# A change to a kernel

A Trainium2 kernel in raw Bass. Each change is traced through the code before it is run; then its result is given, and at the end why.

## The inputs

From the reference program:

~~~python
kernel_name = 'mk_seq_preln_d1_jaxref_r4_ad0c8f'
~~~

The reference program's inputs, by name, type and shape:

~~~text
L0_attn_x: float32 [4, 1024, 512]
L0_attn_W_xproj: float32 [96, 512]
L0_attn_W_dt: float32 [512, 64]
L0_attn_b_dt: float32 [512]
L0_attn_A_log: float32 [512, 16]
L0_attn_D_param: float32 [512]
L0_ffn_w_fc: float32 [2048, 512]
L0_ffn_w_proj: float32 [512, 2048]
~~~

## The kernel

This version passes the check below. Parts that the changes do not touch are left out, as marked.

~~~python
from contextlib import ExitStack
import concourse.bass as bass
from concourse import mybir
ALU = mybir.AluOpType
ACT = mybir.ActivationFunctionType
AX = mybir.AxisListType
F32 = mybir.dt.float32
F16 = mybir.dt.float16
P = 128
LN_EPS = 1e-5
BIT_EPS = 1e-6
QB = 128.0
def build(nc, x, wx_t, wdt_t, b_dt, a_log, d_param, w_pieces, out):
    B, L, D = x.shape
    NS = a_log.shape[2]
    R = wdt_t.shape[0]
    WP, _, F = w_pieces.shape
    ND = D // P
    CH = 512
    NT = CH // P
    HALVES = L // CH
    STEPS = NS * ND
    FC = F // P
    NB = F // 512
    TILES = B * L // P
    XRING = 4
    BS = 3
    CG = 4
    BEHIND = 3
    LAG = 5
    DVE_ADD, DVE_STATS, DVE_U, DVE_W, DVE_E, DVE_LN, DVE_SKIP = 3, [0, 1, 2, 4], 8, 12, 34, 44, 53
    SOFT_AT = [DVE_E + k for k in (0, 1, 2, 2, 3, 4, 4, 5, 6, 6, 7, 8)] + [DVE_LN + k for k in range(4)]
    POOL_RSTD, POOL_DU = 6, 47
    PE_SKIP, PE_U, PE_DC, PE_B, PE_Z, PE_DU = 3, [10, 12, 14, 16], [17, 19, 21, 23], 28, [29, 32, 34, 36], [51, 53, 55, 57]
    ACT_LN = 45
    xc = x.rearrange("b l d -> (b l) d").rearrange("(c a p) d -> p c a d", p=P, a=NT)
    oc = out.rearrange("b l d -> (b l) d").rearrange("(i p) d -> p i d", p=P)
    x1_dram = nc.dram_tensor("x1_dram", (B * L, D), F32).ap()
    x1c = x1_dram.rearrange("(c a p) d -> p c a d", p=P, a=NT)
    x1i = x1_dram.rearrange("(i p) d -> p i d", p=P)
    c_dram = nc.dram_tensor("c_dram", (B * HALVES, NS, CH), F32).ap()
    with ExitStack() as ctx:
        def sb(name, shape, dt=F32):
            return ctx.enter_context(nc.sbuf_tensor(name, shape, dt))
        def ps(name, shape, dt=F32):
            return ctx.enter_context(nc.psum_tensor(name, shape, dt))
        def sem(name):
            return ctx.enter_context(nc.semaphore(name))
        ident = sb("ident", [P, P])
        ones = sb("ones", [P, P])
        wx = sb("wx", [P, ND, R + 2 * NS])
        wdt = sb("wdt", [R, D])
        bdt = sb("bdt", [P, ND])
        dpar = sb("dpar", [P, ND])
        neg_a = sb("neg_a", [P, ND, NS])
        w = sb("w", [P, WP, F], F16)
        wsum = sb("wsum", [P, WP])
        gam = sb("gam", [P, 2])
        thr = sb("thr", [P, WP])
        nthr = sb("nthr", [P, WP])
        mhalf = sb("mhalf", [P, 4])
        ln_eps = sb("ln_eps", [P, 4])
        bit_eps = sb("bit_eps", [P, 1])
        inv_f = sb("inv_f", [P, 1])
        gsum = sb("gsum", [P, 2])
        spare = sb("spare", [P, 1])
        xa = sb("xa", [P, NT, D])
        xb = sb("xb", [P, NT, D])
        s1 = sb("s1", [P, NT * D])
        raw = sb("raw", [P, F])
        ut = sb("ut", [P, ND, CH])
        delta = sb("delta", [P, 2, ND, CH])
        dut = sb("dut", [P, 2, NT, D])
        s2 = [dut[:, k].rearrange("p a d -> p (a d)") for k in range(2)]
        dc = sb("dc", [P, CH])
        bt = sb("bt", [P, 2, NT, NS])
        bs = sb("bs", [P, BS, NT, D])
        da = sb("da", [P, 4, CH])
        hh = sb("hh", [P, 4, CH])
        pp = sb("pp", [P, 4, CH])
        hst = sb("hst", [P, STEPS])
        st6 = sb("st6", [P, NT, 6])
        mv = sb("mv", [P, NT, 2])
        rs = sb("rs", [P, NT])
        cb = sb("cb", [P, CG, NS // CG * CH])
        y = ps("y", [P, NT, 512])
        dbu = ps("dbu", [P, 2, 512])
        aux = ps("aux", [P, 2, 512])
        w_in = sem("w_in")
        xa_in = sem("xa_in")
        xb_in = sem("xb_in")
        sum_in = [sem(f"sum_in{k}") for k in range(WP)]
        raw_in = sem("raw_in")
# ... lines 94 to 101 left out
        mv_ready = sem("mv_ready")
        bn_ready = sem("bn_ready")
        ve_ready = sem("ve_ready")
        rs_ready = sem("rs_ready")
        u_ready = sem("u_ready")
        aux_full = sem("aux_full")
        aux_free = sem("aux_free")
        c_stored = sem("c_stored")
        cb_in = [sem(f"cb_in{k}") for k in range(CG)]
        z_ready = sem("z_ready")
        ud_ready = sem("ud_ready")
        e_ready = sem("e_ready")
        l_ready = sem("l_ready")
        dchain = sem("dchain")
        du_ready = sem("du_ready")
        skip_done = sem("skip_done")
        bs_ready = sem("bs_ready")
        btr_done = sem("btr_done")
        exp_ready = sem("exp_ready")
        scan_done = sem("scan_done")
        prod_done = sem("prod_done")
        rtr_done = sem("rtr_done")
        x1_added = sem("x1_added")
        x1_out = sem("x1_out")
        state_saved = sem("state_saved")
        AUXN = 14
        BTR0, SCAN0, PROD0, RTR0, AUX0 = 8, 4, 4, 4, 2
        assert HALVES == 2
        LAST = B * HALVES - 1
        def is_first(c):
            return isinstance(c, int) and c == 0
        def has_next(c):
            return not (isinstance(c, int) and c == LAST)
        def carry_wait(value):
            if not isinstance(value, int):
                nc.vector.tensor_copy(spare[:, :], ones[:, 0:1])
        def chunks(eng, chunk):
            chunk(0, 0, 0)
            with eng.Fori(0, B - 1) as b:
                chunk(b * HALVES + 1, 1, b)
                chunk(b * HALVES + 2, 0, b + 1)
            chunk(LAST, 1, B - 1)
        with nc.Block() as block:
            @block.sync
            def _(sp):
                sp.dma_start(xa[:, :, :], xc[:, 0]).then_inc(xa_in, 16)
                sp.dma_start(wx[:, :, :], wx_t.rearrange("(a p) e -> p a e", p=P)).then_inc(w_in, 16)
                sp.dma_start(wdt[:, :], wdt_t).then_inc(w_in, 16)
                sp.dma_start(bdt[:, :], b_dt).then_inc(w_in, 16)
                sp.dma_start(dpar[:, :], d_param).then_inc(w_in, 16)
                sp.dma_start(neg_a[:, :, :], a_log).then_inc(w_in, 16)
                for k in range(WP):
                    if k >= CG:
                        sp.wait_ge(abs_done[0], k - CG + 1)
                    sp.dma_start(cb[:, k % CG, :], w_pieces[k]).then_inc(sum_in[k], 16)
                sp.dma_start(xb[:, :, :], xc[:, 0]).then_inc(xb_in, 16)
                sp.wait_ge(u_ready, 1)
                sp.dma_start(xa[:, :, :], xc[:, 1]).then_inc(xa_in, 16)
                def store_c(c):
                    sp.wait_ge(aux_free, c * AUXN + (AUX0 + 5))
                    sp.dma_start(c_dram[bass.ds(c, 1)].rearrange("o n t -> (o n) t"), dc[R:R + NS, :]).then_inc(c_stored, 16)
                    sp.wait_ge(c_stored, c * 16 + 16)
                def spread_c(c, g):
                    rows = c_dram[bass.ds(c, 1), g * (NS // CG):(g + 1) * (NS // CG), :]
                    sp.dma_start(cb[:, g, :], rows.rearrange("o n t -> (o n t)").partition_broadcast(P)).then_inc(cb_in[g], 16)
                store_c(0)
                sp.wait_ge(abs_done[1], WP - CG)
                for g in range(CG):
                    spread_c(0, g)
                def batch(b, more):
                    for h in range(HALVES):
                        c = b * HALVES + h
                        nxt = h + 1 < HALVES or more
                        sp.wait_ge(tern_done, c * NT + NT)
                        sp.dma_start(raw[:, :], w_pieces[bass.ds(c, 1)].rearrange("o p f -> (o p) f")).then_inc(raw_in, 16)
                        if more:
                            sp.wait_ge(u_ready, c + 2)
                            sp.dma_start(xa[:, :, :], xc[:, bass.ds(c + 2, 1)]).then_inc(xa_in, 16)
                        if nxt:
                            store_c(c + 1)
                            for g in range(CG):
                                sp.wait_ge(prod_done, c * STEPS + (PROD0 + (g + 1) * STEPS // CG))
                                spread_c(c + 1, g)
                        sp.wait_ge(x1_added, c * NT + 2 * NT)
                        sp.dma_start(x1c[:, bass.ds(c, 1)], xb[:, :, :]).then_inc(x1_out, 16)
                        if nxt:
                            sp.wait_ge(x1_out, c * 16 + 16)
                            sp.dma_start(xb[:, :, :], xc[:, bass.ds(c + 1, 1)]).then_inc(xb_in, 16)
                with sp.Fori(0, B - 1) as b:
                    batch(b, True)
                batch(B - 1, False)
                sp.wait_ge(x1_out, 16 * B * HALVES)
            @block.gpsimd
            def _(pool):
                nc.gpsimd.memset(ident[:, :], 0.0).then_inc(id_ready, 1)
                nc.gpsimd.memset(ones[:, :], 1.0).then_inc(id_ready, 1)
                nc.gpsimd.memset(dc[:, :], 0.0).then_inc(id_ready, 1)
                nc.gpsimd.memset(mhalf[:, :], -0.5).then_inc(const_ready, 1)
                nc.gpsimd.memset(ln_eps[:, :], LN_EPS).then_inc(const_ready, 1)
                nc.gpsimd.memset(bit_eps[:, :], BIT_EPS).then_inc(const_ready, 1)
                nc.gpsimd.memset(inv_f[:, :], 1.0 / F).then_inc(const_ready, 1)
                pool.wait_ge(id_ready, 3)
                nc.gpsimd.affine_select(out=ident[:, :], in_=ident[:, :], compare_op=ALU.not_equal, fill=1.0,
                                        base=0, pattern=[[-1, P]], channel_multiplier=1).then_inc(id_ready, 1)
                pool.wait_ge(const_ready, 4)
                def rstd(c):
                    pool.wait_ge(mv_ready, c + 1)
                    nc.gpsimd.tensor_tensor(rs[:, :], mv[:, :, 1], ln_eps[:, :], ALU.add).then_inc(ve_ready, 1)
                    pool.wait_ge(ve_ready, c + 1)
                    nc.gpsimd.tensor_tensor(rs[:, :], rs[:, :], mhalf[:, :], ALU.pow).then_inc(rs_ready, 1)
                def du(c, h, a):
                    pool.wait_ge(dchain, c * 16 + (13 + a))
                    nc.gpsimd.tensor_tensor(s1[:, a * CH:(a + 1) * CH], delta[:, h, a], ut[:, a], ALU.mult).then_inc(du_ready, 1)
                rstd(0)
                for a in range(ND):
                    du(0, 0, a)
                pool.sem_inc(prod_done, PROD0)
                def chunk(c, h, b):
                    nxt = has_next(c)
                    for s in range(STEPS):
                        if nxt and s == POOL_RSTD:
                            rstd(c + 1)
                        if nxt and POOL_DU <= s < POOL_DU + ND:
                            du(c + 1, 1 - h, s - POOL_DU)
                        n = s // ND
                        per = NS // CG
                        if s % (ND * per) == 0:
                            pool.wait_ge(cb_in[n // per], c * 16 + 16)
                        pool.wait_ge(scan_done, c * STEPS + (SCAN0 + s + 1))
                        pool.wait_ge(rtr_done, c * STEPS + (s + 1))
                        nc.gpsimd.tensor_tensor(pp[:, s % 4], hh[:, s % 4], cb[:, n // per, n % per * CH:(n % per + 1) * CH],
                                                ALU.mult).then_inc(prod_done, 1)
                chunks(pool, chunk)
            @block.scalar
            def _(act):
                def magnitudes(k):
                    act.wait_ge(sum_in[k], 16)
                    nc.scalar.activation(w[:, k], cb[:, k % CG, :], ACT.Abs, accum_out=wsum[:, k:k + 1]).then_inc(abs_done[1], 1)
                def evac_ut(c, a):
                    act.wait_ge(skip_done, c + 1)
                    act.wait_ge(aux_full, c * AUXN + (a + 1))
                    nc.scalar.activation(ut[:, a], aux[:, a % 2], ACT.Copy).then_inc(aux_free, 1)
                def evac_dc(c):
                    act.wait_ge(aux_full, c * AUXN + 5)
                    if not isinstance(c, int) or c > 0:
                        act.wait_ge(c_stored, c * 16)
                    nc.scalar.activation(dc[0:R + 2 * NS, :], aux[0:R + 2 * NS, 0], ACT.Copy).then_inc(aux_free, 1)
                def evac_bt(c, h):
                    act.wait_ge(aux_full, c * AUXN + 6)
                    nc.scalar.activation(bt[:, h], aux[:, 1].rearrange("p (a n) -> p a n", a=NT)[:, :, R + NS:R + 2 * NS],
                                         ACT.Copy).then_inc(aux_free, 1)
                def evac_z(c, h, a):
                    act.wait_ge(aux_full, c * AUXN + (7 + a))
                    nc.scalar.activation(delta[:, h, a], aux[:, a % 2], ACT.Identity, bias=bdt[:, a:a + 1]).then_inc(z_ready, 1)
                    nc.scalar.activation(s2[h][:, a * CH:(a + 1) * CH], aux[:, a % 2], ACT.Abs,
                                         bias=bdt[:, a:a + 1]).then_inc(aux_free, 1)
                def exp_z(c, h, a):
                    act.wait_ge(aux_free, c * AUXN + (AUX0 + 7 + a))
                    nc.scalar.activation(s1[:, a * CH:(a + 1) * CH], s2[h][:, a * CH:(a + 1) * CH], ACT.Exp,
                                         scale=-1.0).then_inc(e_ready, 1)
                def log_z(c):
                    act.wait_ge(dchain, c * 16 + 11)
                    nc.scalar.activation(s1[:, :], s1[:, :], ACT.Ln, bias=1.0).then_inc(l_ready, 1)
                def scale_b(h, n, t):
                    i = nc.scalar.activation(bs[:, n % BS, t], dut[:, h, t], ACT.Copy, scale=bt[:, h, t, n:n + 1])
                    if t == NT - 1:
                        i.then_inc(bs_ready, 1)
                def evac_dut(c, h, t):
                    act.wait_ge(aux_full, c * AUXN + (11 + t))
                    nc.scalar.activation(dut[:, h, t], aux[:, t % 2], ACT.Copy).then_inc(aux_free, 1)
                act.sem_inc(aux_free, AUX0)
                for a in range(ND):
                    evac_ut(0, a)
                evac_dc(0)
                evac_bt(0, 0)
                for a in range(ND):
                    evac_z(0, 0, a)
                for a in range(ND):
                    exp_z(0, 0, a)
                log_z(0)
                act.wait_ge(w_in, 5 * 16)
                nc.scalar.activation(neg_a[:, :, :], neg_a[:, :, :], ACT.Exp).then_inc(prep, 1)
                for k in range(CG, WP):
                    magnitudes(k)
                for t in range(NT):
                    evac_dut(0, 0, t)
                def chunk(c, h, b):
                    nxt = has_next(c)
                    act.wait_ge(aux_free, c * AUXN + (AUX0 + AUXN))
                    for s in range(STEPS):
                        n, a = divmod(s, ND)
                        if nxt:
                            k = s - LAG
                            if k in PE_U:
                                evac_ut(c + 1, PE_U.index(k))
                            if k == PE_DC[-1]:
                                evac_dc(c + 1)
                            if k == PE_B:
                                evac_bt(c + 1, 1 - h)
                            if k in PE_Z:
                                evac_z(c + 1, 1 - h, PE_Z.index(k))
                            if k - 1 in PE_Z:
                                exp_z(c + 1, 1 - h, PE_Z.index(k - 1))
                            if s == ACT_LN:
                                log_z(c + 1)
                            if k in PE_DU:
                                evac_dut(c + 1, 1 - h, PE_DU.index(k))
                        if s == 0:
                            act.wait_ge(btr_done, c * STEPS + BTR0)
                            for t in range(NT):
                                scale_b(h, 0, t)
                        act.wait_ge(scan_done, c * STEPS + (s + 1))
                        nc.scalar.activation(da[:, s % 4], delta[:, h, a], ACT.Exp,
                                             scale=neg_a[:, a, n:n + 1]).then_inc(exp_ready, 1)
                        if n + 1 < NS:
                            if a == 0:
                                act.wait_ge(btr_done, c * STEPS + (s + BTR0 - 4))
                            scale_b(h, n + 1, a)
                    if nxt:
                        for k in PE_DU:
                            if k + LAG >= STEPS:
                                evac_dut(c + 1, 1 - h, PE_DU.index(k))
                act.wait_ge(prep, 2)
                chunks(act, chunk)
            @block.tensor
            def _(pe):
                pe.sem_inc(rtr_done, RTR0)
                pe.sem_inc(btr_done, BTR0)
                pe.sem_inc(skip_done, 1)
                pe.wait_ge(id_ready, 4)
                def make_ut(c, a):
                    pe.wait_ge(u_ready, c + 1)
                    pe.wait_ge(aux_free, c * AUXN + (a + 1))
                    for t in range(NT):
                        i = nc.tensor.transpose(aux[:, a % 2, t * P:(t + 1) * P],
                                                s1[:, t * D + a * P:t * D + (a + 1) * P], ident[:, :])
                    i.then_inc(aux_full, 1)
                def make_dc(c, a):
                    if a == 0:
                        pe.wait_ge(aux_free, c * AUXN + (AUX0 + 3))
                    if a == ND - 1:
                        pe.wait_ge(aux_free, c * AUXN + (AUX0 + 4))
                    i = nc.tensor.matmul(aux[0:R + 2 * NS, 0], wx[:, a], ut[:, a], start=(a == 0), stop=(a == ND - 1))
                    if a == ND - 1:
                        i.then_inc(aux_full, 1)
                def make_bt(c):
                    pe.wait_ge(aux_free, c * AUXN + (AUX0 + 5))
                    for t in range(NT):
                        i = nc.tensor.transpose(aux[:, 1, t * P:(t + 1) * P], dc[:, t * P:(t + 1) * P], ident[:, :])
                    i.then_inc(aux_full, 1)
                def make_z(c, a):
                    pe.wait_ge(aux_free, c * AUXN + (7 + a))
                    nc.tensor.matmul(aux[:, a % 2], wdt[:, a * P:(a + 1) * P], dc[0:R, :],
                                     start=True, stop=True).then_inc(aux_full, 1)
                def make_dut(c, t):
                    pe.wait_ge(du_ready, c * ND + ND)
                    pe.wait_ge(aux_free, c * AUXN + (11 + t))
                    for a in range(ND):
                        i = nc.tensor.transpose(aux[:, t % 2, a * P:(a + 1) * P],
                                                s1[:, a * CH + t * P:a * CH + (t + 1) * P], ident[:, :])
                    i.then_inc(aux_full, 1)
                for a in range(ND):
                    make_ut(0, a)
                pe.wait_ge(w_in, 5 * 16)
                for a in range(ND):
                    make_dc(0, a)
                make_bt(0)
                for a in range(ND):
                    make_z(0, a)
                for t in range(NT):
                    make_dut(0, t)
                pe.wait_ge(abs_done[0], CG)
                pe.wait_ge(abs_done[1], WP - CG)
                nc.tensor.matmul(y[:, 0, 0:WP], ones[:, :], wsum[:, :], start=True, stop=True).then_inc(gam_psum, 1)
                pe.wait_ge(prep, 2)
                pe.wait_ge(gam_ready, 1)
                def chunk(c, h, b):
                    nxt = has_next(c)
                    def spread_b(s):
                        n, a = divmod(s, ND)
                        pe.wait_ge(bs_ready, c * NS + (n + 1))
                        pe.wait_ge(scan_done, c * STEPS + (SCAN0 + s - 1))
                        for t in range(NT):
                            i = nc.tensor.transpose(dbu[:, s % 2, t * P:(t + 1) * P],
                                                    bs[:, n % BS, t, a * P:(a + 1) * P], ident[:, :])
                        i.then_inc(btr_done, 1)
                    def skip():
                        pe.wait_ge(ud_ready, c * ND + ND)
                        for t in range(NT):
                            pe.wait_ge(x1_added, c * NT + (t + 1))
                            for a in range(ND):
                                i = nc.tensor.matmul(y[:, t, a * P:(a + 1) * P], ut[:, a, t * P:(t + 1) * P],
                                                     ident[:, :], is_transpose=True, start=(a == 0), stop=False,
                                                     skip_group_check=True)
                        i.then_inc(skip_done, 1)
                    def gather(c, s):
                        n, a = divmod(s, ND)
                        pe.wait_ge(prod_done, c * STEPS + (PROD0 + s + 1))
                        for t in range(NT):
                            i = nc.tensor.matmul(y[:, t, a * P:(a + 1) * P], pp[:, s % 4, t * P:(t + 1) * P],
                                                 ident[:, :], is_transpose=True, start=False,
                                                 stop=(s == STEPS - 1), skip_group_check=True)
                        i.then_inc(rtr_done, 1)
                    for s in range(STEPS):
                        spread_b(s)
                        if s == PE_SKIP:
                            skip()
                        if s >= BEHIND:
                            gather(c, s - BEHIND)
                        elif not is_first(c):
                            gather(c - 1, s - BEHIND + STEPS)
                        if nxt:
                            if s in PE_U:
                                make_ut(c + 1, PE_U.index(s))
                            if s in PE_DC:
                                make_dc(c + 1, PE_DC.index(s))
                            if s == PE_B:
                                make_bt(c + 1)
                            if s in PE_Z:
                                make_z(c + 1, PE_Z.index(s))
                            if s in PE_DU:
                                make_dut(c + 1, PE_DU.index(s))
                    if not nxt:
                        for s in range(STEPS - BEHIND, STEPS):
                            gather(c, s)
                chunks(pe, chunk)
            @block.vector
            def _(dve):
                def stats(c, t):
                    if t == 0:
                        dve.wait_ge(xa_in, c * 16 + 16)
                    i = nc.vector.bn_stats(st6[:, t], xa[:, t])
                    if t == NT - 1:
                        i.then_inc(bn_ready, 1)
                def aggregate(c):
                    dve.wait_ge(bn_ready, c + 1)
                    carry_wait(c)
                    for t in range(NT):
                        i = nc.vector.bn_aggr(mv[:, t], st6[:, t])
                    i.then_inc(mv_ready, 1)
                def normalise(c, t):
                    if t == 0:
                        dve.wait_ge(rs_ready, c + 1)
                        if not isinstance(c, int) or c > 0:
                            dve.wait_ge(aux_full, c * AUXN)
                    i = nc.vector.tensor_scalar(s1[:, t * D:(t + 1) * D], xa[:, t], mv[:, t, 0:1], rs[:, t:t + 1],
                                                ALU.subtract, ALU.mult)
                    if t == NT - 1:
                        i.then_inc(u_ready, 1)
                def softplus(c, h, k):
                    a, op = divmod(k, 3) if k < 3 * ND else (k - 3 * ND, 3)
                    z = delta[:, h, a]
                    e = s1[:, a * CH:(a + 1) * CH]
                    r = s2[h][:, a * CH:(a + 1) * CH]
                    if op == 0:
# ... lines 457 to 470 left out
                def scale_u(c, a):
                    dve.wait_ge(du_ready, c * ND + (a + 1))
                    nc.vector.tensor_scalar(ut[:, a], ut[:, a], dpar[:, a:a + 1], None, ALU.mult).then_inc(ud_ready, 1)
                def add_x(c):
                    dve.wait_ge(xb_in, c * 16 + 16)
                    dve.wait_ge(rtr_done, c * STEPS + (RTR0 + STEPS))
                    for t in range(NT):
                        nc.vector.tensor_tensor(xb[:, t], y[:, t], xb[:, t], ALU.add).then_inc(x1_added, 1)
                def ternarise(c, k):
                    q, second = divmod(k, 2)
                    if k == 0:
                        dve.wait_ge(raw_in, c * 16 + 16)
                    r = raw[:, q * CH:(q + 1) * CH]
                    o = w[:, bass.ds(c, 1), q * CH:(q + 1) * CH].rearrange("p o f -> p (o f)")
                    if not second:
                        nc.vector.tensor_scalar(o, r, nthr[:, bass.ds(c, 1)], None, ALU.is_lt).then_inc(below_done, 1)
                    else:
                        dve.wait_ge(below_done, c * NT + (q + 1))
                        nc.vector.scalar_tensor_tensor(o, r, thr[:, bass.ds(c, 1)], o, ALU.is_gt,
                                                       ALU.subtract).then_inc(tern_done, 1)
# ... lines 491 to 520 left out
                def chunk(c, h, b):
                    nxt = has_next(c)
                    if h > 0:
                        dve.wait_ge(state_saved, b * NS + NS)
                    for s in range(STEPS):
                        n, a = divmod(s, ND)
                        if s == DVE_ADD and not is_first(c):
                            add_x(c - 1)
                        if nxt:
                            if s in DVE_STATS:
                                stats(c + 1, DVE_STATS.index(s))
                            if s == DVE_STATS[-1] + 1:
                                aggregate(c + 1)
                            if DVE_U <= s < DVE_U + 2:
                                normalise(c + 1, 2 * (s - DVE_U))
                                normalise(c + 1, 2 * (s - DVE_U) + 1)
                            for k, at in enumerate(SOFT_AT):
                                if s == at:
                                    softplus(c + 1, 1 - h, k)
                            if DVE_SKIP <= s < DVE_SKIP + ND:
                                scale_u(c + 1, s - DVE_SKIP)
                        if DVE_W <= s < DVE_W + 8:
                            ternarise(c, s - DVE_W)
                        if h == 0 and a == 0 and n > 0:
                            dve.wait_ge(state_saved, b * NS + n)
                        dve.wait_ge(exp_ready, c * STEPS + (s + 1))
                        dve.wait_ge(btr_done, c * STEPS + (BTR0 + s + 1))
                        dve.wait_ge(prod_done, c * STEPS + (s + 1))
                        nc.vector.tensor_tensor_scan(hh[:, s % 4], da[:, s % 4], dbu[:, s % 2],
                                                     hst[:, s:s + 1] if h > 0 else 0.0,
                                                     ALU.mult, ALU.add).then_inc(scan_done, 1)
                        if h + 1 < HALVES and a == ND - 1:
                            dve.wait_ge(scan_done, c * STEPS + (SCAN0 + s + 1))
                            nc.vector.tensor_copy(hst[:, n * ND:(n + 1) * ND], hh[:, :, CH - 1]).then_inc(state_saved, 1)
                chunks(dve, chunk)
                add_x(LAST)
        cf = cb[:, :, :].rearrange("p g f -> p (g f)")
        hb = cf[:, 0:2 * F].rearrange("p (r f) -> p r f", r=2)
        hi = cf[:, 2 * F:3 * F].bitcast(F16).rearrange("p (r f) -> p r f", r=2)
        lo = cf[:, 3 * F:4 * F].bitcast(F16).rearrange("p (r f) -> p r f", r=2)
        xt = xb
        xaf = xa[:, :, :].rearrange("p a d -> p (a d)")
        xq = xaf[:, 0:2 * D].rearrange("p (r d) -> p r d", r=2)
        xhi = xaf[:, 2 * D:3 * D].bitcast(F16).rearrange("p (r d) -> p r d", r=2)
        xlo = xaf[:, 3 * D:4 * D].bitcast(F16).rearrange("p (r d) -> p r d", r=2)
        squares = raw
        w1 = w[:, 0:ND, :]
        w2 = w[:, ND:WP, :].rearrange("p g (q d) -> p (g q) d", q=4)
        tiny = sb("tiny", [P, 4, 24])
        xst6 = sb("xst6", [P, 6])
        tb = dbu
        ob = aux
        xt_in = [sem(f"xt_in{k}") for k in range(XRING)]
        out_done = sem("out_done")
        chain = sem("chain")
        pchain = sem("pchain")
        xq_ready = sem("xq_ready")
        hq_ready = sem("hq_ready")
        t_full = sem("t_full")
        hi_done = sem("hi_done")
        lo_done = sem("lo_done")
        z_full = sem("z_full")
        gelu_done = sem("gelu_done")
        mean_done = sem("mean_done")
        centred = sem("centred")
        squared = sem("squared")
        o_full = sem("o_full")
        res_done = sem("res_done")
        sx_ready = sem("sx_ready")
        sh_ready = sem("sh_ready")
        xmax_ready = sem("xmax_ready")
        hmax_ready = sem("hmax_ready")
        HT = FC // 4
        TPT = 1 + HT
        G = 4
        AHEAD = 3
        RES0 = 2
        XMEAN, XVAR, XA, XK, XMAX = range(5)
        HSUM, HNEG, HSQ, HA, HK, HMAX = 5, 9, 10, 11, 12, 13
        RX, QX, SX, RH, SH = 14, 15, 16, 17, 18
        def missed(i):
            return max(0, i - (TILES - AHEAD)) if isinstance(i, int) else 0
        def t_of_x(i):
            return i if isinstance(i, int) and i < AHEAD else (i - AHEAD) * TPT + (AHEAD + HT)
        def t_of_h(i, k):
            return i * TPT + (AHEAD + k - missed(i))
        def bank_of_h(i, j, k):
            return (j * TPT + AHEAD + k - missed(i)) % 2
        def bank_of_x(i, j):
            return (j * TPT + AHEAD + HT) % 2
        with nc.Block() as block:
            def groups(eng, slot):
                with eng.Fori(0, TILES // G - 1) as g:
                    for j in range(G):
                        slot(g * G + j, j, G)
                for j in range(G):
                    slot(TILES - G + j, j, G - 1 - j)
            @block.sync
            def _(sp):
                for i in range(XRING):
                    sp.dma_start(xt[:, i:i + 1], x1i[:, i:i + 1]).then_inc(xt_in[i], 16)
                def slot(i, j, left):
                    sp.wait_ge(res_done, i + (RES0 + 1))
                    sp.dma_start(oc[:, bass.ds(i, 1)], xt[:, j:j + 1]).then_inc(out_done, 16)
                    if not isinstance(i, int):
                        sp.wait_ge(out_done, i * 16 + 16)
                        sp.dma_start(xt[:, j:j + 1], x1i[:, bass.ds(i + XRING, 1)]).then_inc(xt_in[j], 16)
                groups(sp, slot)
                sp.wait_ge(out_done, 16 * TILES)
            @block.gpsimd
            def _(pool):
                count = [0]
                def link(ins, base):
                    count[0] += 1
                    ins.then_inc(pchain, 1)
                    pool.wait_ge(pchain, base + count[0])
                def scale_x(i, j, base, n):
                    count[0] = n
                    var, r, q = (tiny[:, j, k:k + 1] for k in (XVAR, RX, QX))
                    pool.wait_ge(xmax_ready, i + 1)
                    link(nc.gpsimd.tensor_tensor(r, var, ln_eps[:, 0:1], ALU.add), base)
                    link(nc.gpsimd.tensor_tensor(r, r, mhalf[:, 0:1], ALU.pow), base)
                    link(nc.gpsimd.tensor_tensor(q, r, r, ALU.mult), base)
                    link(nc.gpsimd.tensor_tensor(q, q, var, ALU.mult), base)
                    link(nc.gpsimd.tensor_tensor(q, q, bit_eps[:, :], ALU.add), base)
                    link(nc.gpsimd.tensor_tensor(q, q, mhalf[:, 0:1], ALU.pow), base)
                    link(nc.gpsimd.tensor_tensor(r, r, q, ALU.mult), base)
                    link(nc.gpsimd.tensor_tensor(r, r, tiny[:, j, XA:XA + 1], ALU.mult), base)
                    nc.gpsimd.tensor_tensor(tiny[:, j, SX:SX + 1], r, gam[:, 0:1], ALU.mult).then_inc(sx_ready, 1)
                    return count[0]
                def scale_h(i, j, base, n):
                    count[0] = n
                    r = tiny[:, j, RH:RH + 1]
                    pool.wait_ge(hmax_ready, i + 1)
                    pool.wait_ge(squared, i + 1)
                    link(nc.gpsimd.tensor_tensor(r, tiny[:, j, HSQ:HSQ + 1], inv_f[:, :], ALU.mult), base)
                    link(nc.gpsimd.tensor_tensor(r, r, bit_eps[:, :], ALU.add), base)
                    link(nc.gpsimd.tensor_tensor(r, r, mhalf[:, 0:1], ALU.pow), base)
                    link(nc.gpsimd.tensor_tensor(r, r, tiny[:, j, HA:HA + 1], ALU.mult), base)
                    nc.gpsimd.tensor_tensor(tiny[:, j, SH:SH + 1], r, gam[:, 1:2], ALU.mult).then_inc(sh_ready, 1)
                    return count[0]
                n = 0
                for i in range(AHEAD):
                    n = scale_x(i, i, 0, n)
                n0 = scale_h(0, 0, 0, n)
                def slot(i, j, left):
                    base = i * 12 + (n0 - 8 * missed(i))
                    n = 0
                    if left > 0:
                        n = scale_h(i + 1, (j + 1) % G, base, n)
                    if left >= AHEAD:
                        scale_x(i + AHEAD, (j + AHEAD) % G, base, n)
                groups(pool, slot)
            @block.scalar
            def _(act):
                def gelu(i, j, k):
                    if k == 0:
                        act.wait_ge(sx_ready, i + 1)
                    act.wait_ge(z_full, i * NB + (k + 1))
                    nc.scalar.activation(hb[:, j % 2, k * 512:(k + 1) * 512], y[:, k], ACT.Gelu, scale=tiny[:, j, SX:SX + 1],
                                         accum_out=tiny[:, j, HSUM + k:HSUM + k + 1]).then_inc(gelu_done, 1)
                def centre(i, j):
                    t = tiny[:, j]
                    act.wait_ge(gelu_done, i * NB + NB)
                    nc.scalar.activation(t[:, 19:19 + NB], t[:, HSUM:HSUM + NB], ACT.Copy, scale=-1.0 / F,
                                         accum_out=t[:, HNEG:HNEG + 1]).then_inc(mean_done, 1)
                    act.wait_ge(mean_done, i + 1)
                    nc.scalar.activation(hb[:, j % 2], hb[:, j % 2], ACT.Identity, bias=t[:, HNEG:HNEG + 1]).then_inc(centred, 1)
                def square(i, j):
                    t = tiny[:, j]
                    act.wait_ge(centred, i + 1)
                    if not isinstance(i, int) or i > 0:
                        act.wait_ge(squared, i)
                    nc.scalar.activation(squares[:, :], hb[:, j % 2], ACT.Square, accum_out=t[:, HSQ:HSQ + 1]).then_inc(squared, 1)
                def hi_x(i, j, bank):
                    act.wait_ge(t_full, t_of_x(i) + 1)
                    nc.scalar.activation(xhi[:, j % 2], tb[:, bank], ACT.Copy).then_inc(hi_done, 1)
                def hi_h(i, j, k):
                    act.wait_ge(t_full, t_of_h(i, k) + 1)
                    nc.scalar.activation(hi[:, j % 2, k * 512:(k + 1) * 512], tb[:, bank_of_h(i, j, k)],
                                         ACT.Copy).then_inc(hi_done, 1)
                hi_x(0, 0, 0)
                hi_x(1, 1, 1)
                for k in range(NB):
                    gelu(0, 0, k)
                hi_x(2, 2, 0)
                centre(0, 0)
                square(0, 0)
                for k in range(NB):
                    gelu(1, 1, k)
                centre(1, 1)
                def slot(i, j, left):
                    hi_h(i, j, 0)
                    hi_h(i, j, 1)
                    if left > 0:
                        square(i + 1, (j + 1) % G)
                    if left > 1:
                        gelu(i + 2, (j + 2) % G, 0)
                    hi_h(i, j, 2)
                    hi_h(i, j, 3)
                    if left > 1:
                        gelu(i + 2, (j + 2) % G, 1)
                    if left > 1:
                        gelu(i + 2, (j + 2) % G, 2)
                    if left >= AHEAD:
                        hi_x(i + AHEAD, j + AHEAD, bank_of_x(i, j))
                    if left > 1:
                        gelu(i + 2, (j + 2) % G, 3)
                        centre(i + 2, (j + 2) % G)
                groups(act, slot)
            @block.tensor
            def _(pe):
                def z(i, j, k):
                    if k == 0:
                        pe.wait_ge(lo_done, t_of_x(i) + 1)
                        pe.wait_ge(hi_done, t_of_x(i) + 1)
                    if not isinstance(i, int) or i > 0:
                        pe.wait_ge(gelu_done, i * NB + (k + 1 - NB))
                    for v, part in enumerate((xhi, xlo)):
                        for a in range(ND):
                            m = nc.tensor.matmul(y[:, k], part[:, j % 2, a * P:(a + 1) * P], w1[:, a, k * 512:(k + 1) * 512],
                                                 start=(v == 0 and a == 0), stop=(v == 1 and a == ND - 1))
                    m.then_inc(z_full, 1)
                def free_bank(t):
                    pe.wait_ge(hi_done, t - 1)
                    pe.wait_ge(lo_done, t - 1)
                def transpose_x(i, j, bank):
                    pe.wait_ge(xq_ready, i + 1)
                    for a in range(ND):
                        m = nc.tensor.transpose(tb[:, bank, a * P:(a + 1) * P], xq[:, j % 2, a * P:(a + 1) * P], ident[:, :])
                    m.then_inc(t_full, 1)
                def transpose_h(i, j, k):
                    free_bank(t_of_h(i, k))
                    for a in range(4):
                        q = k * 4 + a
                        m = nc.tensor.transpose(tb[:, bank_of_h(i, j, k), a * P:(a + 1) * P],
                                                hb[:, j % 2, q * P:(q + 1) * P], ident[:, :])
                    m.then_inc(t_full, 1)
                def project(i, j, k):
                    pe.wait_ge(hi_done, t_of_h(i, k) + 1)
                    pe.wait_ge(lo_done, t_of_h(i, k) + 1)
                    for v, part in enumerate((hi, lo)):
                        for a in range(4):
                            q = k * 4 + a
                            m = nc.tensor.matmul(ob[:, j % 2], part[:, j % 2, q * P:(q + 1) * P], w2[:, q],
                                                 start=(k == 0 and v == 0 and a == 0), stop=(k == HT - 1 and v == 1 and a == 3))
                    if k == HT - 1:
                        m.then_inc(o_full, 1)
# ... lines 769 to 776 left out
                def slot(i, j, left):
                    ahead = left > 1
                    pe.wait_ge(hq_ready, i + 1)
                    transpose_h(i, j, 0)
                    transpose_h(i, j, 1)
                    if ahead:
                        z(i + 2, j + 2, 0)
                    transpose_h(i, j, 2)
                    transpose_h(i, j, 3)
                    if ahead:
                        z(i + 2, j + 2, 1)
                    pe.wait_ge(res_done, i + (RES0 - 1))
                    project(i, j, 0)
                    project(i, j, 1)
                    if ahead:
                        z(i + 2, j + 2, 2)
                    if left >= AHEAD:
                        free_bank(t_of_x(i + AHEAD))
                        transpose_x(i + AHEAD, j + AHEAD, bank_of_x(i, j))
                    if ahead:
                        z(i + 2, j + 2, 3)
                    project(i, j, 2)
                    project(i, j, 3)
                groups(pe, slot)
            @block.vector
            def _(dve):
                count = [0]
                def link(ins, base, aggregate=False):
                    count[0] += 1
                    ins.then_inc(chain, 1)
                    dve.wait_ge(chain, base + count[0])
                    if aggregate:
                        carry_wait(base)
                def quantise_x(i, j, base, n, freed):
                    count[0] = n
                    t = tiny[:, j]
                    q = xq[:, j % 2]
                    dve.wait_ge(xt_in[j], i * 4 + (16 - 4 * j))
                    link(nc.vector.bn_stats(xst6[:, :], xt[:, j]), base, True)
                    link(nc.vector.bn_aggr(t[:, XMEAN:XMEAN + 2], xst6[:, :]), base)
                    if freed is not None:
                        dve.wait_ge(t_full, freed)
                    link(nc.vector.tensor_scalar(q, xt[:, j], t[:, XMEAN:XMEAN + 1], None, ALU.subtract), base)
                    link(nc.vector.tensor_reduce(t[:, XMAX:XMAX + 1], q, AX.X, ALU.max, apply_absolute_value=True), base)
                    nc.vector.tensor_scalar(t[:, XA:XA + 1], t[:, XMAX:XMAX + 1], 1.0 / QB, None,
# ... lines 822 to 839 left out
                def low_part(k, bank, hi_part, lo_part):
                    dve.wait_ge(hi_done, k + 1)
                    nc.vector.scalar_tensor_tensor(lo_part, tb[:, bank], -QB, hi_part, ALU.max, ALU.subtract).then_inc(lo_done, 1)
# ... lines 843 to 850 left out
                def slot(i, j, left):
                    base = i * 7 + (n0 - 5 * missed(i))
                    n = 0
                    for k in range(HT):
                        low_part(t_of_h(i, k), bank_of_h(i, j, k), hi[:, j % 2, k * 512:(k + 1) * 512],
                                 lo[:, j % 2, k * 512:(k + 1) * 512])
                    if left >= AHEAD:
                        n = quantise_x(i + AHEAD, (j + AHEAD) % G, base, n, t_of_h(i, 0) + 1)
                    if left > 0:
                        quantise_h(i + 1, (j + 1) % G, base, n)
                    if left >= AHEAD:
                        p = (j + AHEAD) % 2
                        low_part(t_of_x(i + AHEAD), bank_of_x(i, j), xhi[:, p], xlo[:, p])
                    dve.wait_ge(o_full, i + 1)
                    dve.wait_ge(sh_ready, i + 1)
                    nc.vector.scalar_tensor_tensor(xt[:, j], ob[:, j % 2], tiny[:, j, SH:SH + 1], xt[:, j],
                                                   ALU.mult, ALU.add).then_inc(res_done, 1)
                groups(dve, slot)
def kernel(L0_attn_x, L0_attn_W_xproj, L0_attn_W_dt, L0_attn_b_dt, L0_attn_A_log, L0_attn_D_param,
# ... lines 870 to 890 left out
    args = [nc.dram_tensor(f"in_{k}", a.shape, mybir.dt.from_np(a.dtype), kind="ExternalInput").ap()
            for k, a in arrays.items()]
    out = nc.dram_tensor("out", arrays["x"].shape, F32, kind="ExternalOutput").ap()
# ... lines 894 to 897 left out
~~~

## The check

Each version is built for the chip and then run in the instruction-level simulator with its race detector on. The run must end, and the outputs must be finite and agree with the reference within bounds. A version can fail by a data race, a semaphore race, a deadlock, NaN or inf, wrong values, a read of memory that it has not written, or a refusal by the build. The simulator fills memory that was never written with NaN and refuses most reads of bytes that still belong to an earlier tile.

## Change 1, to the kernel above

~~~diff
--- before.py
+++ after.py
@@ -30,8 +30,8 @@
     LAG = 5
     DVE_ADD, DVE_STATS, DVE_U, DVE_W, DVE_E, DVE_LN, DVE_SKIP = 3, [0, 1, 2, 4], 8, 12, 34, 44, 53
     SOFT_AT = [DVE_E + k for k in (0, 1, 2, 2, 3, 4, 4, 5, 6, 6, 7, 8)] + [DVE_LN + k for k in range(4)]
-    POOL_RSTD, POOL_DU = 6, 47
-    PE_SKIP, PE_U, PE_DC, PE_B, PE_Z, PE_DU = 3, [10, 12, 14, 16], [17, 19, 21, 23], 28, [29, 32, 34, 36], [51, 53, 55, 57]
+    POOL_RSTD, POOL_DU = 6, 46
+    PE_SKIP, PE_U, PE_DC, PE_B, PE_Z, PE_DU = 3, [10, 12, 14, 16], [17, 19, 21, 23], 28, [29, 32, 34, 36], [51, 53, 54, 55]
     ACT_LN = 45
     xc = x.rearrange("b l d -> (b l) d").rearrange("(c a p) d -> p c a d", p=P, a=NT)
     oc = out.rearrange("b l d -> (b l) d").rearrange("(i p) d -> p i d", p=P)
@@ -67,6 +67,7 @@
         xa = sb("xa", [P, NT, D])
         xb = sb("xb", [P, NT, D])
         s1 = sb("s1", [P, NT * D])
+        xt = s1[:, :].rearrange("p (i d) -> p i d", i=XRING)
         raw = sb("raw", [P, F])
         ut = sb("ut", [P, ND, CH])
         delta = sb("delta", [P, 2, ND, CH])
@@ -122,6 +123,7 @@
         prod_done = sem("prod_done")
         rtr_done = sem("rtr_done")
         x1_added = sem("x1_added")
+        xt_in = [sem(f"xt_in{k}") for k in range(XRING)]
         x1_out = sem("x1_out")
         state_saved = sem("state_saved")
         AUXN = 14
@@ -182,6 +184,10 @@
                             for g in range(CG):
                                 sp.wait_ge(prod_done, c * STEPS + (PROD0 + (g + 1) * STEPS // CG))
                                 spread_c(c + 1, g)
+                        if not has_next(c):
+                            sp.wait_ge(aux_full, B * HALVES * AUXN)
+                            for i in range(XRING):
+                                sp.dma_start(xt[:, i:i + 1], x1i[:, i:i + 1]).then_inc(xt_in[i], 16)
                         sp.wait_ge(x1_added, c * NT + 2 * NT)
                         sp.dma_start(x1c[:, bass.ds(c, 1)], xb[:, :, :]).then_inc(x1_out, 16)
                         if nxt:
@@ -190,7 +196,6 @@
                 with sp.Fori(0, B - 1) as b:
                     batch(b, True)
                 batch(B - 1, False)
-                sp.wait_ge(x1_out, 16 * B * HALVES)
             @block.gpsimd
             def _(pool):
                 nc.gpsimd.memset(ident[:, :], 0.0).then_inc(id_ready, 1)
@@ -263,7 +268,7 @@
                     act.wait_ge(dchain, c * 16 + 11)
                     nc.scalar.activation(s1[:, :], s1[:, :], ACT.Ln, bias=1.0).then_inc(l_ready, 1)
                 def scale_b(h, n, t):
-                    i = nc.scalar.activation(bs[:, n % BS, t], dut[:, h, t], ACT.Copy, scale=bt[:, h, t, n:n + 1])
+                    i = nc.scalar.activation(bs[:, (n + h) % BS, t], dut[:, h, t], ACT.Copy, scale=bt[:, h, t, n:n + 1])
                     if t == NT - 1:
                         i.then_inc(bs_ready, 1)
                 def evac_dut(c, h, t):
@@ -285,9 +290,11 @@
                     magnitudes(k)
                 for t in range(NT):
                     evac_dut(0, 0, t)
+                act.wait_ge(aux_free, AUX0 + AUXN)
+                for t in range(NT):
+                    scale_b(0, 0, t)
                 def chunk(c, h, b):
                     nxt = has_next(c)
-                    act.wait_ge(aux_free, c * AUXN + (AUX0 + AUXN))
                     for s in range(STEPS):
                         n, a = divmod(s, ND)
                         if nxt:
@@ -306,10 +313,6 @@
                                 log_z(c + 1)
                             if k in PE_DU:
                                 evac_dut(c + 1, 1 - h, PE_DU.index(k))
-                        if s == 0:
-                            act.wait_ge(btr_done, c * STEPS + BTR0)
-                            for t in range(NT):
-                                scale_b(h, 0, t)
                         act.wait_ge(scan_done, c * STEPS + (s + 1))
                         nc.scalar.activation(da[:, s % 4], delta[:, h, a], ACT.Exp,
                                              scale=neg_a[:, a, n:n + 1]).then_inc(exp_ready, 1)
@@ -317,10 +320,11 @@
                             if a == 0:
                                 act.wait_ge(btr_done, c * STEPS + (s + BTR0 - 4))
                             scale_b(h, n + 1, a)
-                    if nxt:
-                        for k in PE_DU:
-                            if k + LAG >= STEPS:
-                                evac_dut(c + 1, 1 - h, PE_DU.index(k))
+                        elif nxt:
+                            if a == 0:
+                                act.wait_ge(btr_done, c * STEPS + (s + BTR0))
+                            act.wait_ge(aux_free, c * AUXN + (AUXN + AUX0 + 11 + a))
+                            scale_b(1 - h, 0, a)
                 act.wait_ge(prep, 2)
                 chunks(act, chunk)
             @block.tensor
@@ -383,7 +387,7 @@
                         pe.wait_ge(scan_done, c * STEPS + (SCAN0 + s - 1))
                         for t in range(NT):
                             i = nc.tensor.transpose(dbu[:, s % 2, t * P:(t + 1) * P],
-                                                    bs[:, n % BS, t, a * P:(a + 1) * P], ident[:, :])
+                                                    bs[:, (n + h) % BS, t, a * P:(a + 1) * P], ident[:, :])
                         i.then_inc(btr_done, 1)
                     def skip():
                         pe.wait_ge(ud_ready, c * ND + ND)
@@ -558,7 +562,6 @@
         hb = cf[:, 0:2 * F].rearrange("p (r f) -> p r f", r=2)
         hi = cf[:, 2 * F:3 * F].bitcast(F16).rearrange("p (r f) -> p r f", r=2)
         lo = cf[:, 3 * F:4 * F].bitcast(F16).rearrange("p (r f) -> p r f", r=2)
-        xt = xb
         xaf = xa[:, :, :].rearrange("p a d -> p (a d)")
         xq = xaf[:, 0:2 * D].rearrange("p (r d) -> p r d", r=2)
         xhi = xaf[:, 2 * D:3 * D].bitcast(F16).rearrange("p (r d) -> p r d", r=2)
@@ -570,7 +573,6 @@
         xst6 = sb("xst6", [P, 6])
         tb = dbu
         ob = aux
-        xt_in = [sem(f"xt_in{k}") for k in range(XRING)]
         out_done = sem("out_done")
         chain = sem("chain")
         pchain = sem("pchain")
@@ -617,8 +619,7 @@
                     slot(TILES - G + j, j, G - 1 - j)
             @block.sync
             def _(sp):
-                for i in range(XRING):
-                    sp.dma_start(xt[:, i:i + 1], x1i[:, i:i + 1]).then_inc(xt_in[i], 16)
+                sp.wait_ge(x1_out, 16 * B * HALVES)
                 def slot(i, j, left):
                     sp.wait_ge(res_done, i + (RES0 + 1))
                     sp.dma_start(oc[:, bass.ds(i, 1)], xt[:, j:j + 1]).then_inc(out_done, 16)
~~~

### Trace

1. The hunks, in order.
 - `POOL_DU` 47→46 and `PE_DU` → [51, 53, 54, 55]: step numbers of `du` and `make_dut`/`evac_dut`; s1, aux, dut.
 - `xt` becomes a view of `s1`, [P, 4, 512] as `xb` was; `xt = xb` goes.
 - `xt_in` semaphores are created earlier.
 - SP preloads `xt` at the last chunk, after `aux_full`; s1, x1_dram.
 - The `x1_out` wait moves to the start of the second block's SP stream, and the preload there goes.
 - `scale_b` and `spread_b` index bs by `(n + h) % BS`.
 - ACT: n = 0 is scaled ahead, before chunk 0 and in steps 60..63 of the previous chunk; the chunk-start `aux_free` wait, the `s == 0` block with its `btr_done` wait, and the trailing `evac_dut` loop go.

2. Sizes. `CH = 512`, NT = 4. `s1[:, a * CH:(a + 1) * CH]` over NT*D, with `aux` banks of 512, fits D = 512, ND = 4. The calls `w2 = w[:, ND:WP, :]` and the `w[:, c]` indexing fit WP = 8, so B = 4 and LAST = 7. `cb` and `F` fit NS = 16, STEPS = 64. ND = 4, BS = 3 and NS = 16 matter below. Should NS differ, the slot arithmetic would need redoing; `hb`, `hi` and `lo` take 4F columns of the CG × (NS // CG × CH) in `cb`, which with F = 2048 gives NS = 16.

3. Preload of `xt` into s1. SP waits `aux_full` ≥ 8·14 = 112. Per chunk PE gives 4 + 1 + 1 + 4 + 4 = 14, the last four by `make_dut`, which is the last reader of s1. `make_dut` waits `du_ready` for all four; Pool's `du` waits `dchain` 13 + a, which follows the softplus steps (partly left out). So s1 is idle after 112. The source rows are tiles 0..3, chunk 0, whose store SP waited on by `sp.wait_ge(x1_out, c * 16 + 16)` at c = 0. `make_dut(7)` runs in chunk 6, so SP is not held by its own later work. This access closes.

4. The moved `x1_out` wait. The final store reads xb, which the second block no longer touches. SP reloads tiles 4 and up only after `sp.wait_ge(x1_out, 16 * B * HALVES)`. `quantise_x` waits `xt_in[j]` at i*4 + 16 - 4j, which is 16 for i = 0..3 and 32 for i = 4, j = 0; one preload plus one reload gives those counts. The new names exist before use. Closed.

5. `PE_DU` and liveness. `make_dut(c+1, 3)` at PE step 55 waits `aux_free` (c+1)·14 + 14, that is 12 real evacuations after the preset of 2, so `evac_dut` 1, which ACT issues at s = 58 (k = 53). ACT reaches s = 58 once scan 53 is done (exp 57 waits 58 - 4 = 54 scans); scan 53 needs spread 53, already issued by PE. ACT then runs dut 2 at s = 59 and dut 3 at s = 60. All k + 5 are ≤ 60, so the removed trailing loop had nothing left to do. `du` at Pool steps 46..49 needs `dchain` 13..16, from softplus at DVE steps 44..47, whose log ACT issues at s = 45; none of these waits on a product at or past 46. No cycle.

6. Scaling n = 0 ahead, reads. At s = 60 + a ACT waits `aux_free` ≥ c·14 + 14 + 2 + 11 + a, which is exactly `evac_dut(c+1, a)`, the eleventh-plus-a evacuation of chunk c+1; `evac_bt` is the sixth. `evac_dut` 3 stands before it in ACT's own stream. The removed chunk-start wait is covered by the a = 3 case, and for chunk 0 by `act.wait_ge(aux_free, AUX0 + AUXN)`. `bs_ready` still rises in order: n = 15 at s = 59, the next n = 0 at s = 63.

7. Scaling n = 0 ahead, the slot it overwrites. From h = 0 to h = 1: the target is slot 1, held by n = 13. From h = 1 to h = 0: the target is slot 0, held by n = 14 ((14 + 1) % 3 = 0). At s = 60 the wait is `btr_done` ≥ c·64 + 60 + 8; less the preset 8, spreads 0..59 are complete, so n = 14 has been read. Both closed. Liveness: spread 59 needs scan 57, whose exp is already issued, so ACT is not waiting on itself.

8. Next writer: n = 1 in the new chunk, `scale_b(h, n + 1, a)` at s = 0..3. Is its slot free? The guard at s = 0 is `btr_done` ≥ c·64 + 0 + 8 - 4, real c·64 - 4: the previous chunk's spreads 0..59 are done, 60..63 not.
 - Into h = 1 (c = 1): slot (1 + 1) % 3 = 2; the previous h = 0 chunk held n = 14 there, n = 15 in slot 0. Safe.
 - Into h = 0 (c = 2): slot (1 + 0) % 3 = 1; the previous h = 1 chunk held n = 15 in (15 + 1) % 3 = 1. Same slot, and its readers are spreads 60..63 of chunk 1.
 The rotation by h makes 16 entries continue a ring of 3 once, but at the next chunk h returns to 0 where the ring needs offset 2.

9. Could another wait order that write after spreads 60..63? In chunk 2 at s = 0 ACT also waits `scan_done` ≥ 128 + 1, less preset 4: 125 scans, the last being chunk 1's s = 60. Scan 60 waited for spread 60 through `btr_done`, so only spread 60 is ordered. Spread 61 waits scan 59, spread 62 waits scan 60, spread 63 waits scan 61; nothing ACT has seen follows them. Yet `spread_b(61..63)` reads `bs[:, 1, t, ...]` for all t, t = 0 included, while ACT writes `bs[:, 1, 0]` at s = 0. At s = 1 it writes t = 1 with only spread 61 ordered. The removed `act.wait_ge(btr_done, c * STEPS + BTR0)` at s = 0 was the line that required all earlier spreads. The Trainium skill's overview of the architecture says engines run in parallel and are ordered only by semaphores, so TensorE's reads and ScalarE's write are unordered.

10. Does a later step meet the same problem? n = 2 at s = 4 waits real c·64, all of the previous chunk, so only n = 1 is exposed. It recurs at every h = 1 to h = 0 boundary (c = 2, 4, 6). The values also suffer: spread 63 needs scan 61, while ACT's write follows scan 60 after one exp, so new data of n = 1 can be transposed as n = 15.

11. Weighing. The s1 preload, the moved waits and the step numbers close, and no cycle or illegal operand shows. The fault at chunk 2, s = 0, is an unordered write by ScalarE to bs slot 1 against TensorE reads of the previous chunk's n = 15. The missing order is certain on every schedule; wrong values are a consequence that depends on timing. The forecast is a data race on `bs`.

Verdict before the run: it fails with a data race (chance of passing: 4 in 100).

### Result

The version failed with a data race.

~~~text
RaceCondition: Single-core race (core 0)
WRITE(bs) without proper synchronization with prior op READ(bs) which is PE instruction #1154, but this WRITE is only synchronized with PE instructions through #1149.
Prior Instruction I-4678 :  PE Matmult wait:S[scan_done]>=R[PE_tmp_4675] out=[dt.float32@dbu_set+512:[[1024, 128], [1, 128]]] in=[dt.float32@ident_set:[[128, 128], [1, 128]], dt.float32@bs_set+2176:[[6144, 128], [1, 128]]] start_tensor_calc=True stop_tensor_calc=True is_transpose=True tile_size=(128, 128) tile_position=(0, 0) 
Current Instruction I-2205 : ACT Activation wait:S[btr_done]>=R[Activation_tmp_2202] out=[dt.float32@bs_set+2048:[[6144, 128], [1, 512]]] in=[dt.float32@dut_set:[[4096, 128], [1, 512]], 0, dt.float32@bt_set+1:[[128, 128], [1, 1]], 0] func=ActivationFunctionType.Copy 
~~~

## Trying a fix

Steps 8 and 9 found this fault. The current ACT write, bs_set+2048 with bt_set+1, is n = 1, t = 0, h = 0 into slot 1; the prior PE read, bs_set+2176, is spread 61. PE order known through #1149 stops short of #1154.

~~~diff
--- before.py
+++ after.py
@@ -319,5 +319,5 @@
                         if n + 1 < NS:
                             if a == 0:
-                                act.wait_ge(btr_done, c * STEPS + (s + BTR0 - 4))
+                                act.wait_ge(btr_done, c * STEPS + (max(s - 4, 0) + BTR0))
                             scale_b(h, n + 1, a)
                         elif nxt:
~~~

At s = 0 the guard becomes c * STEPS + BTR0, so spreads 60..63 of the previous chunk precede all four n = 1 writes; from s = 4 on it is unchanged. Chunk 0 is met by the preset. Spread 63 needs scan 61, whose exp ACT has already issued, so no cycle appears. No count or space changes. The remaining risk is a second fault, in the s1 preload or the retimed steps, that the race hid. Chance of passing: 88 in 100.

The patched version passed the check.

The pass confirms that the longer wait closes the race and that no second fault stood behind it in the simulator; the patched version was not run on a chip. The patch cures the fault but adds more order than needed: for h = 1, n = 1 goes to slot 2, last held by n = 14, which the old guard covered. It gives up the old guard's four-spread lag at s = 0 there too. The change otherwise stays whole, and the printed lines show no other place to mend.

## Why change 1 failed

The rule, from the code: a ring slot may be rewritten only when its last readers are ordered before the write, here by a wait that counts them or through another wait that follows them. Before the change n = 1 went to slot 1, last held by n = 13, so the guard's lag of four spreads was harmless; n = 0 went to slot 0, held by n = 15, and the removed `btr_done` wait covered that.

A chip is exposed too: ScalarE and TensorE run in parallel, ordered only by semaphores, as the trace's skill reference says.

The trace in hindsight. Steps 8 and 9 decided it and hold: the slot collision from h = 1 to h = 0, and spread 60 as the last one ordered.

Step 2's sizes were inferred; the message's partition strides 6144 and 128 fit NT*D = 2048 and NS = 16. Steps 3 and 5 rested partly on the left-out softplus lines. The patched version keeps the `s1` preload, the moved `x1_out` wait and the new `PE_DU`, so its pass settles those doubts for the simulator, for these hunks together.

To carry over. When ring entries are written ahead across a chunk boundary and the slot index is rotated by a parity, compute the slot of the last old entry and the first new ones at both parities, and check that each write is ordered after all readers of the old entry, by a wait that counts them or through another wait, as `scan_done` ordered spread 60 here.
